# Recurrent attention loop: fp16 high/low split of the tanh tile for the energy matmuls, halved inverse-transform product, and separate history semaphores

A Trainium2 kernel in raw Bass, reviewed for correctness before it was run.

## The reference

~~~python
import numpy as np
import jax
import jax.numpy as jnp
def _softmax(x, axis=-1):
    return jax.nn.softmax(x, axis=axis)
def _gelu(x):
    return jax.nn.gelu(x, approximate=True)
def _silu(x):
    return jax.nn.silu(x)
def _sigmoid(x):
    return jax.nn.sigmoid(x)
def _layernorm(x, axis=-1, eps=1e-05):
    m = jnp.mean(x, axis=axis, keepdims=True)
    v = jnp.var(x, axis=axis, keepdims=True)
    return (x - m) / jnp.sqrt(v + eps)
def _scatter_add(tgt, idx, src, axis=0):
    return tgt.at[idx].add(src)
def _segment_sum(src, seg, n):
    return jax.ops.segment_sum(src, seg, n)
kernel_name = 'mk_xattn_ffn_d2_seqx_r8_8b6f01'
def setup_inputs(seed: int=0):
    np.random.seed(seed)
    _w = jnp.asarray
    def _rec_inputs():
        import jax
        import jax.numpy as jnp
        _rk = jax.random.key(seed)
        x = -0.0003929 + 0.9999 * jax.random.normal(jax.random.fold_in(_rk, 1), (4, 256, 512), jnp.float32)
        _lenS = 256 - jax.random.randint(jax.random.fold_in(_rk, 7), (4,), 0, max(1, 256 // 4) + 1, jnp.int32)
        _lenS2 = 64 - jax.random.randint(jax.random.fold_in(_rk, 8), (4,), 0, max(1, 64 // 4) + 1, jnp.int32)
        _ctx_1024P = jax.random.normal(jax.random.fold_in(_rk, 11), (4, 16, 128), jnp.float32)
        _ctx_1024c = jax.random.dirichlet(jax.random.fold_in(_rk, 511), 0.3 * jnp.ones((16,), jnp.float32), (4, 64))
        _ctx_1024t = jnp.einsum('bsk,bkd->bsd', _ctx_1024c, _ctx_1024P)
        _ctx_1024t = _ctx_1024t * jax.lax.rsqrt(jnp.mean(jnp.square(_ctx_1024t)) + 1e-12) * 0.953939
        ctx_1024 = -1.39393e-06 + 0.999914 * (_ctx_1024t + 0.3 * jax.random.normal(jax.random.fold_in(_rk, 611), (4, 64, 128), jnp.float32))
        _validS = jnp.arange(256)[None, :] < _lenS[:, None]
        _validS2 = jnp.arange(64)[None, :] < _lenS2[:, None]
        _causal = jnp.tril(jnp.ones((256, 256), dtype=bool))
        mask_SxS2_ff0 = jnp.where(jnp.ones((256, 64), dtype=bool), 0.0, -1000000000.0).astype(jnp.float32)
        return (x, ctx_1024, _lenS2, mask_SxS2_ff0)
    x, ctx_1024, _lenS2, mask_SxS2_ff0 = _rec_inputs()
    def _L0_xattn_setup():
        import math
        import jax, jax.numpy as jnp
        import numpy as np
        N_HEADS = 32
        N_KV_HEADS = 8
        N_REP = N_HEADS // N_KV_HEADS
        HEAD_DIM = 512 // N_HEADS
        key = jax.random.key(seed)
        kq, kk, kv = jax.random.split(key, 3)
        B, S, T = (2, 256, 256)
        q = jax.random.normal(kq, (B, S, N_HEADS * HEAD_DIM), dtype=jnp.float32)
        k = jax.random.normal(kk, (B, T, N_KV_HEADS * HEAD_DIM), dtype=jnp.float32)
        v = jax.random.normal(kv, (B, T, N_KV_HEADS * HEAD_DIM), dtype=jnp.float32)
        mask = jnp.zeros((S, T), dtype=jnp.float32)
        return {'q': q, 'k': k, 'v': v, 'start_pos': 0, 'mask': mask}
    _L0_xattn_all = _L0_xattn_setup()
    _L0_xattn_in = {k: v for k, v in _L0_xattn_all.items() if k in ()}
    del _L0_xattn_all
    def _L0_ffn_setup():
        import jax, jax.numpy as jnp
        import numpy as np
        H = 512
        I = 1792
        G = 128
        def dequant(q, s, g=G):
            O, In = q.shape
            return (q.reshape(O, In // g, g).astype(s.dtype) * s[:, :, None]).reshape(O, In)
        key = jax.random.key(seed)
        ks = jax.random.split(key, 7)
        x = jax.random.normal(ks[0], (2, 256, H), dtype=jnp.float32)
        def mk_qlinear(kq, ksc, out_d, in_d):
            q = jax.random.randint(kq, (out_d, in_d), -8, 8, dtype=jnp.int32)
            s = jax.random.uniform(ksc, (out_d, in_d // G), dtype=jnp.float32, minval=0.005, maxval=0.02)
            return (q, s)
        gate_q, gate_s = mk_qlinear(ks[1], ks[2], I, H)
        up_q, up_s = mk_qlinear(ks[3], ks[4], I, H)
        down_q, down_s = mk_qlinear(ks[5], ks[6], H, I)
        return {'x': x, 'gate_q': gate_q, 'gate_s': gate_s, 'up_q': up_q, 'up_s': up_s, 'down_q': down_q, 'down_s': down_s}
    _L0_ffn_all = _L0_ffn_setup()
    _L0_ffn_in = {k: v for k, v in _L0_ffn_all.items() if k in ('gate_q', 'gate_s', 'up_q', 'up_s', 'down_q', 'down_s')}
    del _L0_ffn_all
    def _L1_xattn_setup():
        import jax, jax.numpy as jnp
        import numpy as np
        from jax import lax
        B, T, L, H, C = (32, 64, 128, 64, 512)
        A, FCH, K = (64, 10, 101)
        def _sig(z):
            return jnp.tanh(z * 0.5) * 0.5 + 0.5
        key = jax.random.key(seed)
        ks = jax.random.split(key, 20)
        sc = 0.02
        n = lambda k, sh: jax.random.normal(k, sh, dtype=jnp.float32) * sc
        inp = {'hbatch': jax.random.normal(ks[0], (B, T, 2 * H), dtype=jnp.float32), 'targets': jax.random.normal(ks[1], (B, L, C), dtype=jnp.float32), 'L_sy': n(ks[2], (H, H)), 'L_gy_w': n(ks[3], (H, 2 * H)), 'L_gy_b': jnp.zeros((H,), jnp.float32), 'L_yy_w': n(ks[4], (C, H)), 'L_yy_b': jnp.zeros((C,), jnp.float32), 'L_ys': n(ks[5], (4 * H, C)), 'L_ss': n(ks[6], (4 * H, H)), 'L_gs_w': n(ks[7], (4 * H, 2 * H)), 'L_gs_b': jnp.zeros((4 * H,), jnp.float32), 'Wa_s': n(ks[8], (A, H)), 'Wa_h': n(ks[9], (A, 2 * H)), 'ba': jnp.zeros((A,), jnp.float32), 'conv_w': n(ks[10], (FCH, 1, K)), 'Wa_f': n(ks[11], (A, FCH)), 'va': n(ks[12], (A,)), 'lengths': jax.random.randint(ks[13], (B,), T // 2, T + 1)}
        return inp
    _L1_xattn_all = _L1_xattn_setup()
    _L1_xattn_in = {k: v for k, v in _L1_xattn_all.items() if k in ('L_sy', 'L_gy_w', 'L_gy_b', 'L_yy_w', 'L_yy_b', 'L_ys', 'L_ss', 'L_gs_w', 'L_gs_b', 'Wa_s', 'Wa_h', 'ba', 'conv_w', 'Wa_f', 'va')}
    del _L1_xattn_all
    def _L1_ffn_setup():
        import jax, jax.numpy as jnp
        import numpy as np
        NUM_EXPERTS = 16
        TOP_K = 2
        INTER = 56
        key = jax.random.key(seed)
        k1, k2, k3, k4, k5 = jax.random.split(key, 5)
        B, S, H = (4, 256, 512)
        scale = 0.02
        return {'hid': jax.random.normal(k1, (B, S, H), dtype=jnp.float32), 'gate_w': jax.random.normal(k2, (NUM_EXPERTS, H), dtype=jnp.float32) * scale, 'u': jax.random.normal(k3, (NUM_EXPERTS * INTER, H), dtype=jnp.float32) * scale, 'g': jax.random.normal(k4, (NUM_EXPERTS * INTER, H), dtype=jnp.float32) * scale, 'd': jax.random.normal(k5, (H, NUM_EXPERTS * INTER), dtype=jnp.float32) * scale}
    _L1_ffn_all = _L1_ffn_setup()
    _L1_ffn_in = {k: v for k, v in _L1_ffn_all.items() if k in ('gate_w', 'u', 'g', 'd')}
    del _L1_ffn_all
    return {'x': x, 'ctx_1024': ctx_1024, '_lenS2': _lenS2, 'mask_SxS2_ff0': mask_SxS2_ff0, 'L0_ffn_gate_q': _L0_ffn_in['gate_q'], 'L0_ffn_gate_s': _L0_ffn_in['gate_s'], 'L0_ffn_up_q': _L0_ffn_in['up_q'], 'L0_ffn_up_s': _L0_ffn_in['up_s'], 'L0_ffn_down_q': _L0_ffn_in['down_q'], 'L0_ffn_down_s': _L0_ffn_in['down_s'], 'L1_xattn_L_sy': _L1_xattn_in['L_sy'], 'L1_xattn_L_gy_w': _L1_xattn_in['L_gy_w'], 'L1_xattn_L_gy_b': _L1_xattn_in['L_gy_b'], 'L1_xattn_L_yy_w': _L1_xattn_in['L_yy_w'], 'L1_xattn_L_yy_b': _L1_xattn_in['L_yy_b'], 'L1_xattn_L_ys': _L1_xattn_in['L_ys'], 'L1_xattn_L_ss': _L1_xattn_in['L_ss'], 'L1_xattn_L_gs_w': _L1_xattn_in['L_gs_w'], 'L1_xattn_L_gs_b': _L1_xattn_in['L_gs_b'], 'L1_xattn_Wa_s': _L1_xattn_in['Wa_s'], 'L1_xattn_Wa_h': _L1_xattn_in['Wa_h'], 'L1_xattn_ba': _L1_xattn_in['ba'], 'L1_xattn_conv_w': _L1_xattn_in['conv_w'], 'L1_xattn_Wa_f': _L1_xattn_in['Wa_f'], 'L1_xattn_va': _L1_xattn_in['va'], 'L1_ffn_gate_w': _L1_ffn_in['gate_w'], 'L1_ffn_u': _L1_ffn_in['u'], 'L1_ffn_g': _L1_ffn_in['g'], 'L1_ffn_d': _L1_ffn_in['d']}
def reference(x, ctx_1024, _lenS2, mask_SxS2_ff0, L0_ffn_gate_q, L0_ffn_gate_s, L0_ffn_up_q, L0_ffn_up_s, L0_ffn_down_q, L0_ffn_down_s, L1_xattn_L_sy, L1_xattn_L_gy_w, L1_xattn_L_gy_b, L1_xattn_L_yy_w, L1_xattn_L_yy_b, L1_xattn_L_ys, L1_xattn_L_ss, L1_xattn_L_gs_w, L1_xattn_L_gs_b, L1_xattn_Wa_s, L1_xattn_Wa_h, L1_xattn_ba, L1_xattn_conv_w, L1_xattn_Wa_f, L1_xattn_va, L1_ffn_gate_w, L1_ffn_u, L1_ffn_g, L1_ffn_d):
    import jax
    import jax.numpy as jnp
    def _L0_xattn_ref(q, k, v, start_pos, mask):
        import math
        import jax, jax.numpy as jnp
        import numpy as np
        N_HEADS = 32
        N_KV_HEADS = 8
        N_REP = N_HEADS // N_KV_HEADS
        HEAD_DIM = 512 // N_HEADS
        b, s, _ = q.shape
        t = k.shape[1]
        xq = q.reshape(b, s, N_KV_HEADS, N_REP, HEAD_DIM)
        xk = k.reshape(b, t, N_KV_HEADS, HEAD_DIM)
        xv = v.reshape(b, t, N_KV_HEADS, HEAD_DIM)
        scores = jnp.einsum('bsgrd,btgd->bgrst', xq, xk) / math.sqrt(HEAD_DIM)
        scores = scores + mask
        probs = jax.nn.softmax(scores.astype(jnp.float32), axis=-1).astype(q.dtype)
        out = jnp.einsum('bgrst,btgd->bsgrd', probs, xv)
        return out.reshape(b, s, N_HEADS * HEAD_DIM)
    def _L0_ffn_ref(x, gate_q, gate_s, up_q, up_s, down_q, down_s):
        import jax, jax.numpy as jnp
        import numpy as np
        H = 512
        I = 1792
        G = 128
        def dequant(q, s, g=G):
            O, In = q.shape
            return (q.reshape(O, In // g, g).astype(s.dtype) * s[:, :, None]).reshape(O, In)
        Wg = dequant(gate_q, gate_s)
        Wu = dequant(up_q, up_s)
        Wd = dequant(down_q, down_s)
        gate_score = jax.nn.silu(jnp.einsum('bsh,ih->bsi', x, Wg))
        intermediate = gate_score * jnp.einsum('bsh,ih->bsi', x, Wu)
        return jnp.einsum('bsi,hi->bsh', intermediate, Wd)
    def _L1_xattn_ref(hbatch, targets, L_sy, L_gy_w, L_gy_b, L_yy_w, L_yy_b, L_ys, L_ss, L_gs_w, L_gs_b, Wa_s, Wa_h, ba, conv_w, Wa_f, va, lengths):
        import jax, jax.numpy as jnp
        import numpy as np
        from jax import lax
        B, T, L, H, C = (32, 64, 128, 64, 512)
        A, FCH, K = (64, 10, 101)
        def _sig(z):
            return jnp.tanh(z * 0.5) * 0.5 + 0.5
        Bx, Tx, D = hbatch.shape
        mask = jnp.arange(Tx)[None, :] < lengths[:, None]
        enc_proj = jnp.einsum('btd,ad->bta', hbatch, Wa_h)
        def step(carry, tgt):
            s, c, alpha = carry
            f = lax.conv_general_dilated(alpha, conv_w, (1,), 'SAME', dimension_numbers=('NCH', 'OIH', 'NCH'))
            e = jnp.einsum('a,bta->bt', va, jnp.tanh(enc_proj + (s @ Wa_s.T)[:, None, :] + jnp.einsum('bft,af->bta', f, Wa_f) + ba))
            e = jnp.where(mask, e, jnp.float32(-1e+30))
            alpha_new = jax.nn.softmax(e, axis=1)[:, None, :]
            g = jnp.einsum('bt,btd->bd', alpha_new[:, 0], hbatch)
            y = jnp.tanh(g @ L_gy_w.T + L_gy_b + s @ L_sy.T) @ L_yy_w.T + L_yy_b
            rec = tgt @ L_ys.T + s @ L_ss.T + g @ L_gs_w.T + L_gs_b
            ig, fg, cg, og = jnp.split(rec, 4, axis=1)
            c_next = _sig(fg) * c + _sig(ig) * jnp.tanh(cg)
            s_next = _sig(og) * jnp.tanh(c_next)
            return ((s_next, c_next, alpha_new), y)
        init = (jnp.zeros((Bx, L_sy.shape[0]), hbatch.dtype), jnp.zeros((Bx, L_sy.shape[0]), hbatch.dtype), jnp.zeros((Bx, 1, Tx), hbatch.dtype))
        _, ys = lax.scan(step, init, jnp.swapaxes(targets, 0, 1))
        return jnp.swapaxes(ys, 0, 1)
    def _L1_ffn_ref(hid, gate_w, u, g, d):
        import jax, jax.numpy as jnp
        import numpy as np
        NUM_EXPERTS = 16
        TOP_K = 2
        INTER = 56
        B, S, H = hid.shape
        x = hid.reshape(-1, H)
        bs = x.shape[0]
        logits = x @ gate_w.T
        probs = jax.nn.softmax(logits.astype(jnp.float32), axis=-1)
        vals, idx = jax.lax.top_k(probs, TOP_K)
        vals = vals / jnp.sum(vals, axis=-1, keepdims=True)
        rows = jnp.arange(bs)[:, None]
        w = jnp.zeros((bs, NUM_EXPERTS), dtype=jnp.float32).at[rows, idx].set(vals)
        w = w.astype(x.dtype)
        gate_out = (x @ g.T).reshape(bs, NUM_EXPERTS, INTER)
        up_out = (x @ u.T).reshape(bs, NUM_EXPERTS, INTER)
        h = jax.nn.silu(gate_out) * up_out
        d_r = d.reshape(H, NUM_EXPERTS, INTER)
        out = jnp.einsum('bei,hei,be->bh', h, d_r, w)
        return out.reshape(B, S, H)
    x = x + _L0_xattn_ref(_layernorm(x, axis=-1), ctx_1024, ctx_1024, 0, mask_SxS2_ff0)
    x = x + _L0_ffn_ref(_layernorm(x, axis=-1), L0_ffn_gate_q, L0_ffn_gate_s, L0_ffn_up_q, L0_ffn_up_s, L0_ffn_down_q, L0_ffn_down_s)
    x = x + _L1_xattn_ref(ctx_1024, _layernorm(x, axis=-1), L1_xattn_L_sy, L1_xattn_L_gy_w, L1_xattn_L_gy_b, L1_xattn_L_yy_w, L1_xattn_L_yy_b, L1_xattn_L_ys, L1_xattn_L_ss, L1_xattn_L_gs_w, L1_xattn_L_gs_b, L1_xattn_Wa_s, L1_xattn_Wa_h, L1_xattn_ba, L1_xattn_conv_w, L1_xattn_Wa_f, L1_xattn_va, _lenS2)
    x = x + _L1_ffn_ref(_layernorm(x, axis=-1), L1_ffn_gate_w, L1_ffn_u, L1_ffn_g, L1_ffn_d)
    return x
_drawn_inputs = setup_inputs
def setup_inputs(seed=0):
    import zlib
    import numpy as np
    out = dict(_drawn_inputs(seed))
    spreads = {'mask_SxS2_ff0': (0.0, 0.474),
     'L1_xattn_L_gy_b': (0.0, 0.8),
     'L1_xattn_L_yy_b': (0.0, 0.292),
     'L1_xattn_L_gs_b': (0.0, 0.8),
     'L1_xattn_ba': (0.0, 0.8)}
    factors = {'L1_xattn_L_sy': 8.0,
     'L1_xattn_L_gy_w': 8.0,
     'L1_xattn_L_yy_w': 7.746,
     'L1_xattn_L_ys': 8.0,
     'L1_xattn_L_ss': 8.0,
     'L1_xattn_L_gs_w': 8.0,
     'L1_xattn_Wa_s': 8.0,
     'L1_xattn_Wa_h': 8.0,
     'L1_xattn_conv_w': 23.55,
     'L1_xattn_Wa_f': 8.0,
     'L1_xattn_va': 8.0,
     'L1_ffn_gate_w': 8.0,
     'L1_ffn_u': 8.0,
     'L1_ffn_g': 8.0,
     'L1_ffn_d': 8.0}
    for name, (base, spread) in spreads.items():
        noise = np.random.default_rng([zlib.crc32(name.encode()), seed]).standard_normal(out[name].shape)
        drawn = base * np.exp(spread * noise) if base else spread * noise
        out[name] = jnp.asarray(drawn.astype(out[name].dtype))
    for name, factor in factors.items():
        out[name] = (out[name] * factor).astype(out[name].dtype)
    return out
~~~

## The kernel before

This version passed the check below.

Parts that the change does not touch are left out, as marked.

~~~python
from contextlib import ExitStack
import numpy as np
import concourse.bass as bass
from concourse import mybir
ALU = mybir.AluOpType
ACT = mybir.ActivationFunctionType
F32 = mybir.dt.float32
F16 = mybir.dt.float16
BF16 = mybir.dt.bfloat16
I32 = mybir.dt.int32
U32 = mybir.dt.uint32
AX = mybir.AxisListType
P = 128
B, S, H = 4, 256, 512
T, D = 64, 128
NCH = 2
CL = S // NCH
KT = H // P
HEADS, HD = 32, 16
I0, IT0 = 1792, 14
NE, EI = 16, 56
I1, IT1 = NE * EI, NE * EI // P
J = 64
KW = 101
FCH = 10
TH = T // 2
NF = T
BIG = 1.0e30
EPS = 1e-5
def shape_constants():
# ... lines 31 to 49 left out
    fwd4 = np.tile(fwd.T, (B, 1))
# ... lines 51 to 53 left out
    return {
# ... lines 55 to 60 left out
        "c_iota": np.tile(np.arange(NE, dtype=f32), (P, 1)),
        "c_time": np.tile(np.arange(T, dtype=f32), (B, 1)),
        "c_time2": np.stack([np.tile(np.arange(TH), B), np.tile(np.arange(TH, T), B)]).astype(f32),
        "c_gatescale": np.stack([np.where(np.arange(P) < J, 1.0, 2.0), np.ones(P)], 1).astype(f32),
        "c_batchsel": (bm[None] == four).astype(f32),
        "c_half_batch": np.concatenate([np.repeat(np.eye(2), B, 1), np.tile(-2 * BIG * (np.arange(B)[None] != four), (1, 2))]).astype(f32),
    }
def build(nc, a, out):
    with ExitStack() as ctx:
        def sb(name, shape, dt=F32):
            return ctx.enter_context(nc.sbuf_tensor(name, shape, dt))
        def sem(name):
            return ctx.enter_context(nc.semaphore(name))
# ... lines 74 to 104 left out
        ba2 = sb("ba2", [P, 1])
        lgsT = sb("lgsT", [P, 256])
        lgyT = sb("lgyT", [P, J])
        lssT = sb("lssT", [J, 256])
        lss3 = sb("lss3", [J, 3, 256], BF16)
        lsyT = sb("lsyT", [J, J])
        wasT = sb("wasT", [J, P])
        convw = sb("convw", [FCH, KW])
        wafT = sb("wafT", [FCH, J])
        va2 = sb("va2", [P, 1])
        vah = sb("vah", [P, 2, TH], BF16)
        vae = sb("vae", [P, 2, B])
        fwd = sb("fwd", [P, 2, P], F16)
        inv = sb("inv", [P, TH])
        ker = sb("ker", [KW, 3, P])
        u_sb = sb("u_sb", [KW, J])
        uh = sb("uh", [P, 2, P])
        enc = sb("enc", [P, P])
        enc3 = sb("enc3", [P, 3, P], BF16)
        hg = sb("hg", [P, 2, 256])
        hg3 = interT[:, 7:9, :].rearrange("p a n -> p (a n)").bitcast(BF16)[:, 0:1536].rearrange("p (j h g) -> p j h g", j=3, h=2)
        hy = sb("hy", [P, 2, J])
        onesb = sb("onesb", [P, P], BF16)
        lens = sb("lens", [B, 1], I32)
        lens2 = sb("lens2", [2, B], I32)
        lensf = sb("lensf", [B, 1])
        lens2f = sb("lens2f", [2, B])
        time = sb("time", [B, T])
        time2 = sb("time2", [2, P])
        bsel_f = sb("bsel_f", [B, P])
        etl_f = sb("etl_f", [2 + B, P])
        etr_f = sb("etr_f", [2 + B, 8])
        bsel = sb("bsel", [B, P], BF16)
        maskb = sb("maskb", [B, T], BF16)
        etl = sb("etl", [2 + B, P], BF16)
        etr = sb("etr", [2 + B, 8], BF16)
        bgy = sb("bgy", [J, 1])
        th = interT[:, 6, 0:P]
        nmx = sb("nmx", [P, 1])
        eh = sb("eh", [P, 8], F16)
        el = sb("el", [P, 8], F16)
        ex = sb("ex", [P, 2, 8])
        rinv = sb("rinv", [P, 2, B])
        g1 = sb("g1", [P, 8])
        gat = sb("gat", [P, 8])
        rs = sb("rs", [P, 8])
        ahn = sb("ahn", [P, 8])
        sh = sb("sh", [J, B], F16)
        sl = sb("sl", [J, B], F16)
        qv = krep[:, 0, :, :].rearrange("p b t -> p (b t)").rearrange("p (i b t) -> p i b t", i=2, b=B)
        tfi = sb("tfi", [J, 8])
        xs = sb("xs", [J, 2, 12])
        ab = sb("ab", [J, 8])
        tc_sb = sb("tc_sb", [J, B])
        s2 = sb("s2", [J, 2, B])
        gwT = sb("gwT", [P, KT, NE])
        probs = sb("probs", [P, 2, NE])
# ... lines 162 to 170 left out
        uT = reuse[0:J + 1, S * 12:S * 12 + B * CL].rearrange("p (b l) -> p b l", b=B)
        ahist2 = ahist.rearrange("p (i two) b -> p i two b", two=2)
        shist2 = shist.rearrange("p (i two) b -> p i two b", two=2)
        rin2 = rin[:].rearrange("p (i two) b -> p i two b", two=2)
        bank = [ctx.enter_context(nc.psum_tensor(f"bank{i}", [P, 512], F32)) for i in range(8)]
        nw = KT * I0
# ... lines 177 to 180 left out
        w1g = wbig[:, 0:m1].rearrange("p (k o) -> p k o", k=KT)
        w1u = wbig[:, m1:2 * m1].rearrange("p (k o) -> p k o", k=KT)
        w1d = wbig[:, 2 * m1:2 * m1 + IT1 * H].rearrange("p (k o) -> p k o", k=IT1)
        lyy = wbig[0:J + 1, 3 * m1 + I1:3 * m1 + I1 + H]
        expert = wbig[0:NE, 3 * m1:3 * m1 + I1]
        wT = wbig[0:NE, 3 * m1 + I1 + H:3 * m1 + I1 + H + B * CL]
        names = """vareps_ready mv_ready rstd_ready x_in attn_in w0_in sc_in rec_in setup_in w1_in fin_in out_done
            gdeq_in ln_ready tr_done xT_ready chain pchain achain
            kbd_ready score_done score_read sub_done exp_done pt_done pt_copied av_done attn_done
            deq0 deq1 gu_done th_done inter_done down_done x_added
            rec_done rin_ready
            vbd_zero setup_v setup_mm setup_ps setup_cp setup_a mask_ready scale_ready
            pre_done th_s eb_done et_done mx_ready eh_ready ex_ready el_ready ah_done hg_done rinv_ready ahn_ready
            prod_ready g_ready q_ready tg_ready ab_ready c_ready tc_ready s_ready sh_ready sl_ready sp_done
            hist_done part_ready
            y_done u_ready yy_done lg_done lgx_ready pe_exp wsel_ready wt_done wT_ready""".split()
        s = {n: sem("s_" + n) for n in names}
        w_sc = [sem(f"s_scl{i}") for i in range(2)]
        w_in = [sem(f"s_w{i}") for i in range(3)]
        x_in = [sem(f"s_x{i}") for i in range(2)]
        block = ctx.enter_context(nc.Block())
        SETUP = 25
        DPART = [(0, 3), (3, 6), (6, 9), (9, 12), (12, 14)]
        @block.sync
        def _(sp):
            for c in range(NCH):
                sp.dma_start(x_sb[:, c * B:(c + 1) * B, :], a["x"][:, c * CL:(c + 1) * CL, :].rearrange("b p h -> p b h")).then_inc(x_in[c], 16)
# ... lines 208 to 219 left out
            for n in range(8 + len(DPART)):
# ... lines 221 to 225 left out
                else:
                    i0, i1 = DPART[n - 8]
                    sp.dma_start(sscale[:, n % 2, 0:(i1 - i0) * H],
                                 a["down_sT"][i0:i1, :].rearrange("g h -> (g h)").unsqueeze(0).partition_broadcast(P)).then_inc(w_sc[n % 2], 16)
            sp.dma_start(lys[:], a["LysT"].rearrange("(k p) o -> p k o", p=P)).then_inc(s["rec_in"], 16)
            sp.dma_start(gbias[:], a["gsb2"]).then_inc(s["rec_in"], 16)
# ... lines 232 to 258 left out
        def _(pool):
            nc.gpsimd.memset(vbd[:], 0.0).then_inc(s["pchain"], 1)
            nc.gpsimd.memset(onesb[:], 1.0)
            nc.gpsimd.memset(minus_half[:], -0.5)
            pool.wait_ge(s["pchain"], 1)
            nc.gpsimd.memset(vbd[0:T, :, :, 16:17], 1.0).then_inc(s["pchain"], 1)
            pool.wait_ge(s["pchain"], 2)
            nc.gpsimd.memset(vbd[T:P, :, :, 33:34], 1.0).then_inc(s["vbd_zero"], 1)
            def rstd_of(n):
                pool.wait_ge(s["mv_ready"], n + 1)
                nc.gpsimd.tensor_scalar(vareps[:], mv[:, n % 2, 1:2], EPS, None, ALU.add).then_inc(s["vareps_ready"], 1)
                pool.wait_ge(s["vareps_ready"], n + 1)
                nc.gpsimd.tensor_tensor(rstd[:, n % 2, :], vareps[:], minus_half[:], ALU.pow).then_inc(s["rstd_ready"], 1)
            pool.wait_ge(s["attn_in"], 16 * 12)
            for k in range(NCH * B):
                b = k % B
                rstd_of(12 * (k // B) + b)
                for kt in range(KT):
# ... lines 277 to 279 left out
                    nc.gpsimd.tensor_tensor(
                        kbd[:, n % 2, :].rearrange("p (h t) -> p h t", h=8),
                        krep[:, kt, b, :].unsqueeze(1).broadcast_to([P, 8, T]),
                        headsel[:].unsqueeze(2).broadcast_to([P, 8, T]), ALU.mult).then_inc(s["kbd_ready"], 1)
                if b == B - 1:
                    for j in range(B, 3 * B):
# ... lines 286 to 289 left out
            nc.gpsimd.tensor_scalar(lsyT[:], lsyT[:], 0.5, None, ALU.mult)
            nc.gpsimd.tensor_scalar(wasT[:], wasT[:], 0.5, None, ALU.mult)
            nc.gpsimd.tensor_scalar(lgsT[:, J:2 * J], lgsT[:, J:2 * J], 2.0, None, ALU.mult).then_inc(s["scale_ready"], 1)
            nc.gpsimd.memset(xs[:], 0.0)
            nc.gpsimd.memset(s2[:], 0.0).then_inc(s["s_ready"], 1)
            nc.gpsimd.memset(sh[:], 0.0)
            nc.gpsimd.memset(sl[:], 0.0).then_inc(s["sl_ready"], 1)
            nc.gpsimd.memset(vah[:], 0.0)
            nc.gpsimd.memset(vae[:], 0.0).then_inc(s["pchain"], 1)
            pool.wait_ge(s["deq0"], 8 + len(DPART))
            pool.wait_ge(s["pchain"], 3)
            nc.gpsimd.memset(uT[J:J + 1, :, :], 1.0).then_inc(s["pchain"], 1)
            pool.wait_ge(s["pchain"], 4)
            nc.gpsimd.tensor_copy(vah[0:J, 0, :], va2[0:J, 0:1].broadcast_to([J, TH]))
            nc.gpsimd.tensor_copy(vae[0:J, 0, :], va2[0:J, 0:1].broadcast_to([J, B])).then_inc(s["pchain"], 1)
            pool.wait_ge(s["pchain"], 5)
            nc.gpsimd.tensor_copy(vah[J:P, 1, :], va2[J:P, 0:1].broadcast_to([J, TH]))
            nc.gpsimd.tensor_copy(vae[J:P, 1, :], va2[J:P, 0:1].broadcast_to([J, B])).then_inc(s["setup_v"], 1)
            pool.wait_ge(s["setup_v"], 1)
            nc.gpsimd.tensor_copy(identb[:], ident[:]).then_inc(s["hist_done"], 4)
            with pool.Fori(0, S // 2) as i:
                for par in range(2):
                    l = i * 2 + par
                    pool.wait_ge(s["s_ready"], l + 1)
                    nc.gpsimd.tensor_copy(shist2[:, bass.ds(i, 1), par, :], s2[:, par:par + 1, :]).then_inc(s["hist_done"], 1)
                    pool.wait_ge(s["rinv_ready"], l + 1)
                    nc.gpsimd.tensor_tensor(ahist2[:, bass.ds(i, 1), par, :].rearrange("p one (o b) -> p (one o) b", o=2),
                                            ex[:, par, :].rearrange("p (o b) -> p o b", o=2),
                                            rinv[:, par:par + 1, :].broadcast_to([P, 2, B]), ALU.mult).then_inc(s["hist_done"], 1)
            for n in range(6 * B, 8 * B):
                rstd_of(n)
        @block.vector
        def _(dve):
            chain = [0]
            def link(ins):
                chain[0] += 1
                ins.then_inc(s["chain"], 1)
                dve.wait_ge(s["chain"], chain[0])
            def layernorm(n, k):
                if n >= 2:
                    dve.wait_ge(s["tr_done"], n - 1)
# ... lines 331 to 334 left out
                nc.vector.tensor_scalar(xn[:, q, :], x_sb[:, k, :], mv[:, q, 0:1], rstd[:, q, 0:1],
                                        ALU.subtract, ALU.mult).then_inc(s["ln_ready"], 1)
            def attention(k):
                c = k // B
                for kt in range(KT):
# ... lines 340 to 349 left out
                    link(ins)
                    nc.vector.tensor_tensor(v, v, sc_max.unsqueeze(2).broadcast_to([P, 8, T]), ALU.subtract).then_inc(s["sub_done"], 1)
                dve.wait_ge(s["av_done"], k + 1)
                for h in range(2):
# ... lines 354 to 361 left out
                dve.wait_ge(s["chain"], chain[0])
            def dequantise():
                for n in range(8 + len(DPART)):
                    dve.wait_ge(w_in[min(n // 4, 2)], 16)
# ... lines 366 to 369 left out
                    else:
                        i0, i1 = DPART[n - 8]
                        w = wd[:, i0:i1, :].rearrange("p k o -> p (k o)")
                        sc_ap = sscale[:, n % 2, 0:(i1 - i0) * H]
                    nc.vector.tensor_tensor(w, w.bitcast(I32), sc_ap, ALU.mult).then_inc(s["deq0"], 1)
            def swiglu(base, tiles, expert_weights):
                for it in range(tiles):
                    n = base + it
# ... lines 378 to 382 left out
                    if expert_weights:
                        link(nc.vector.scalar_tensor_tensor(act_sb[:, q, :], act_sb[:, q, :], 0.5, bank[4 + q][:], ALU.mult, ALU.mult))
                        nc.vector.tensor_tensor(interT[:, it, :], act_sb[:, q, :], bank[q][:], ALU.mult).then_inc(s["inter_done"], 1)
                    else:
                        nc.vector.scalar_tensor_tensor(interT[:, it, :], act_sb[:, q, :], 0.5, bank[4 + q][:], ALU.mult, ALU.mult).then_inc(s["inter_done"], 1)
            added = [0]
            def add_residual(k, bk, ready, count):
                dve.wait_ge(ready, count)
                added[0] += 1
                nc.vector.tensor_tensor(x_sb[:, k, :], x_sb[:, k, :], bk[:], ALU.add).then_inc(s["x_added"], 1)
                dve.wait_ge(s["x_added"], added[0])
            for c in range(NCH):
# ... lines 395 to 400 left out
                for b in range(B):
                    layernorm(12 * c + 4 + b, c * B + b)
                swiglu(c * IT0, IT0, False)
                for b in range(B):
                    add_residual(c * B + b, bank[6 + b % 2], s["down_done"], c * B + b + 1)
# ... lines 406 to 408 left out
            link(nc.vector.tensor_copy(lens2f[:], lens2[:]))
            nc.vector.tensor_scalar(maskb[:], time[:], lensf[:, 0:1], -BIG, ALU.is_ge, ALU.mult)
            link(nc.vector.tensor_tensor(time2[:].rearrange("p (b t) -> p b t", b=B), time2[:].rearrange("p (b t) -> p b t", b=B),
                                         lens2f[:].unsqueeze(2).broadcast_to([2, B, TH]), ALU.is_ge))
            link(nc.vector.tensor_scalar(etl_f[0:2, :], time2[:], -BIG, None, ALU.mult))
            nc.vector.tensor_copy(etl[:], etl_f[:])
            nc.vector.tensor_copy(etr[:], etr_f[:])
            nc.vector.tensor_copy(bsel[:], bsel_f[:]).then_inc(s["mask_ready"], 1)
            def in_parts(dst, src):
                for j in range(3):
                    link(nc.vector.tensor_copy(dst[:, j], src))
                    if j < 2:
                        link(nc.vector.tensor_tensor(src, src, dst[:, j], ALU.subtract))
            dve.wait_ge(s["scale_ready"], 1)
            in_parts(lss3[:], lssT[:])
            dve.wait_ge(s["setup_cp"], 2)
            in_parts(enc3[:], enc[:])
            in_parts(hg3, hg[:])
            nc.vector.tensor_copy(mv[0:1, 0, 0:1], mv[0:1, 0, 1:2]).then_inc(s["part_ready"], 1)
            def by_half(ap):
                return ap.rearrange("p (o b) -> p o b", o=2)
            with dve.Fori(0, S // 2) as i:
                for par in range(2):
                    l = i * 2 + par
                    norm = rinv[:, par:par + 1, :].broadcast_to([P, 2, B])
                    dve.wait_ge(s["sp_done"], l + 1)
                    nc.vector.tensor_tensor(rs[:].unsqueeze(1), bank[6][:, 0:8].unsqueeze(1), rin2[:, bass.ds(i, 1), par, :], ALU.add)
                    dve.wait_ge(s["eb_done"], l + 1)
                    nc.vector.tensor_reduce(nmx[:], bank[2][:, 0:T], AX.X, ALU.max, negate=True).then_inc(s["mx_ready"], 1)
                    dve.wait_ge(s["ex_ready"], l + 1)
                    nc.vector.tensor_tensor(el[:], ex[:, par, :], eh[:], ALU.subtract).then_inc(s["el_ready"], 1)
                    dve.wait_ge(s["ah_done"], l + 1)
                    nc.vector.reciprocal(rinv[:, par, :], bank[5][:, 8:12]).then_inc(s["rinv_ready"], 1)
                    dve.wait_ge(s["rinv_ready"], l + 1)
                    nc.vector.tensor_tensor(by_half(ahn[:]), by_half(bank[5][:, 0:8]), norm, ALU.mult).then_inc(s["ahn_ready"], 1)
                    dve.wait_ge(s["hg_done"], l + 1)
                    nc.vector.tensor_tensor(by_half(g1[:]), by_half(bank[4][:, 0:8]), norm, ALU.mult).then_inc(s["prod_ready"], 1)
                    dve.wait_ge(s["prod_ready"], l + 1)
                    nc.vector.tensor_tensor(gat[:], g1[:], rs[:], ALU.add).then_inc(s["g_ready"], 1)
                    dve.wait_ge(s["ahn_ready"], l + 1)
                    nc.vector.tensor_tensor(qv.rearrange("p i b t -> p (i b) t"), inv[:].unsqueeze(1).broadcast_to([P, 8, TH]),
                                            ahn[:].unsqueeze(2).broadcast_to([P, 8, TH]), ALU.mult).then_inc(s["q_ready"], 1)
                    dve.wait_ge(s["tg_ready"], l + 1)
                    nc.vector.scalar_tensor_tensor(ab[:], tfi[:], 1.0, xs[:, par, 0:8], ALU.add, ALU.mult).then_inc(s["ab_ready"], 1)
                    dve.wait_ge(s["ab_ready"], l + 1)
                    nc.vector.scalar_tensor_tensor(xs[:, 1 - par, 0:4], ab[:, 0:4], 0.5, ab[:, 4:8], ALU.mult, ALU.add).then_inc(s["c_ready"], 1)
                    dve.wait_ge(s["hist_done"], 2 * l + 4)
                    dve.wait_ge(s["tc_ready"], l + 1)
                    nc.vector.scalar_tensor_tensor(s2[:, 1 - par, :], xs[:, par, 8:12], 1.0, tc_sb[:], ALU.add, ALU.mult).then_inc(s["s_ready"], 1)
                    dve.wait_ge(s["s_ready"], l + 2)
                    nc.vector.tensor_copy(sh[:], s2[:, 1 - par, :]).then_inc(s["sh_ready"], 1)
                    dve.wait_ge(s["sh_ready"], l + 1)
                    nc.vector.tensor_tensor(sl[:], s2[:, 1 - par, :], sh[:], ALU.subtract).then_inc(s["sl_ready"], 1)
            for c in range(NCH):
                for b in range(B):
                    k = c * B + b
                    add_residual(k, bank[6 + b % 2], s["yy_done"], k + 1)
                    layernorm(24 + k, k)
                for b in range(B):
                    k = c * B + b
                    q = k % 2
                    dve.wait_ge(s["lg_done"], k + 1)
                    link(nc.vector.tensor_reduce(small[:, q, 0:1], bank[2 + q][:, 0:NE], AX.X, ALU.max, negate=True))
                    nc.vector.tensor_copy(small[:, q, 1:2], small[:, q, 0:1]).then_inc(s["lgx_ready"], 1)
                    dve.wait_ge(s["pe_exp"], k + 1)
                    link(nc.vector.max(top8[:, q, :], probs[:, q, :]))
                    nc.vector.tensor_scalar(small[:, q, 2:3], top8[:, q, 0:1], top8[:, q, 1:2], None, ALU.add)
                    link(nc.vector.max_index(idx8[:, q, :], top8[:, q, :], probs[:, q, :]))
                    link(nc.vector.reciprocal(small[:, q, 3:4], small[:, q, 2:3]))
                    link(nc.vector.tensor_copy(idxf[:, q, :], idx8[:, q, 0:2]))
                    link(nc.vector.tensor_scalar(top8[:, q, 0:2], top8[:, q, 0:2], small[:, q, 3:4], None, ALU.mult))
                    for j in range(2):
                        ins = nc.vector.tensor_scalar(wsel[:, q, j, :], iota[:], idxf[:, q, j:j + 1], top8[:, q, j:j + 1], ALU.is_equal, ALU.mult)
                    link(ins)
                    if k >= 2:
# ... lines 484 to 491 left out
        def _(act):
            def copy_xT(n, b):
                act.wait_ge(s["tr_done"], n + 1)
                nc.scalar.activation(xT[:, :, b * CL:(b + 1) * CL], bank[n % 2][:].rearrange("p (k t) -> p k t", k=KT), ACT.Copy).then_inc(s["xT_ready"], 1)
            def attention(k):
                for kt in range(KT):
                    act.wait_ge(s["sub_done"], k * KT + kt + 1)
                    nc.scalar.activation(sc[:, kt, :], sc[:, kt, :], ACT.Exp).then_inc(s["exp_done"], 1)
                for g in range(4):
                    n = 4 * k + g
                    act.wait_ge(s["pt_done"], n + 1)
                    nc.scalar.activation(pT[:, n % 2, :], bank[4 + n % 2][:], ACT.Copy).then_inc(s["pt_copied"], 1)
            def tanh_gate(base, tiles):
                for it in range(tiles):
                    n = base + it
                    act.wait_ge(s["gu_done"], n + 1)
                    if n >= 2:
                        act.wait_ge(s["inter_done"], n - 1)
                    nc.scalar.activation(tanh_sb[:, n % 2, :], bank[2 + n % 2][:], ACT.Tanh, scale=0.5).then_inc(s["th_done"], 1)
            for c in range(NCH):
                for b in range(B):
# ... lines 513 to 521 left out
                if c == 0:
                    act.wait_ge(s["rec_in"], 48)
                    for gp in range(2):
                        last = nc.scalar.activation(gbias[:, gp:gp + 1], gbias[:, gp:gp + 1], ACT.Copy, scale=gscale[:, gp:gp + 1])
                    last.then_inc(s["achain"], 1)
                    act.wait_ge(s["achain"], 1)
                for gp in range(2):
# ... lines 529 to 532 left out
            act.wait_ge(s["setup_mm"], 1)
            act.wait_ge(s["setup_in"], 16 * SETUP)
            nc.scalar.activation(u_sb[:], bank[0][0:KW, 0:J], ACT.Copy).then_inc(s["setup_cp"], 1)
            act.wait_ge(s["setup_mm"], 2)
            nc.scalar.activation(enc[:], bank[1][:, 0:P], ACT.Identity, bias=ba2[:, 0:1])
            nc.scalar.activation(hg[:], bank[2][:].rearrange("p (h g) -> p h g", h=2), ACT.Copy)
            nc.scalar.activation(hy[:], bank[3][:, 0:P].rearrange("p (h g) -> p h g", h=2), ACT.Copy)
            nc.scalar.activation(uh[:], bank[4][:, 0:256].rearrange("p (h g) -> p h g", h=2), ACT.Copy).then_inc(s["setup_cp"], 1)
            with act.Fori(0, S // 2) as i:
                for par in range(2):
                    l = i * 2 + par
                    act.wait_ge(s["pre_done"], l + 1)
                    nc.scalar.activation(th, bank[par][:, 0:P], ACT.Tanh).then_inc(s["th_s"], 1)
                    act.wait_ge(s["et_done"], l + 1)
                    act.wait_ge(s["mx_ready"], l + 1)
                    nc.scalar.activation(eh[:], bank[3][:, 0:8], ACT.Exp, bias=nmx[:, 0:1]).then_inc(s["eh_ready"], 1)
                    nc.scalar.activation(ex[:, par, :], bank[3][:, 0:8], ACT.Exp, bias=nmx[:, 0:1]).then_inc(s["ex_ready"], 1)
                    act.wait_ge(s["g_ready"], l + 1)
                    nc.scalar.activation(xs[:, par, 4:12], gat[J:P, :], ACT.Tanh, scale=0.5)
                    nc.scalar.activation(tfi[:], gat[0:J, :], ACT.Tanh, scale=0.5).then_inc(s["tg_ready"], 1)
                    act.wait_ge(s["c_ready"], l + 1)
                    nc.scalar.activation(tc_sb[:], xs[:, 1 - par, 0:4], ACT.Tanh, scale=0.5).then_inc(s["tc_ready"], 1)
            act.wait_ge(s["fin_in"], 48)
            for c in range(NCH):
                act.wait_ge(s["y_done"], c + 1)
                if c > 0:
                    act.wait_ge(s["yy_done"], B * c)
                nc.scalar.activation(uT[0:J, :, :], bank[4][0:J, :].rearrange("p (l b) -> p b l", b=B),
                                     ACT.Tanh, bias=bgy[:, 0:1]).then_inc(s["u_ready"], 1)
                for b in range(B):
                    if c > 0 and b == 0:
# ... lines 564 to 574 left out
        def _(pe):
            mm = nc.tensor.matmul
            def transposes(n):
                pe.wait_ge(s["ln_ready"], n + 1)
                if n >= 2:
                    pe.wait_ge(s["xT_ready"], n - 1)
                for kt in range(KT):
                    last = nc.tensor.transpose(bank[n % 2][:, kt * P:(kt + 1) * P], xn[:, n % 2, kt * P:(kt + 1) * P], ident[:])
                last.then_inc(s["tr_done"], 1)
            def attention(k, n_ln):
                b = k % B
                pe.wait_ge(s["xT_ready"], n_ln + 1)
                for kt in range(KT):
                    n = k * KT + kt
                    pe.wait_ge(s["kbd_ready"], n + 1)
                    if n >= 2:
                        pe.wait_ge(s["sub_done"], n - 1)
                    mm(bank[2 + n % 2][:], xT[:, kt, b * CL:(b + 1) * CL], kbd[:, n % 2, :], start=True, stop=True).then_inc(s["score_done"], 1)
                for g in range(5):
                    if g < 4:
# ... lines 595 to 598 left out
                        for j in range(4):
                            last = nc.tensor.transpose(bank[4 + n % 2][:, j * P:(j + 1) * P], sc[:, g, j * P:(j + 1) * P], ident[:])
                        last.then_inc(s["pt_done"], 1)
                    if g >= 1:
                        n = 4 * k + g - 1
                        pe.wait_ge(s["pt_copied"], n + 1)
                        for j in range(4):
                            p = 4 * (g - 1) + j
                            last = mm(bank[6 + p // 8][:, (p % 8) * 34:(p % 8) * 34 + 34], pT[:, n % 2, j * P:(j + 1) * P],
                                      vbd[:, b, p // 2, :], start=True, stop=True)
                last.then_inc(s["av_done"], 1)
            def gate_up(base, tiles, g, u, weights):
                for it in range(tiles):
                    n = base + it
# ... lines 613 to 616 left out
                    for w, bk in ((g, bank[2 + n % 2]), (u, bank[4 + n % 2])):
                        for kt in range(KT):
                            last = mm(bk[:], w[:, kt, it * P:(it + 1) * P], xT[:, kt, :], start=(kt == 0), stop=(kt == KT - 1))
                    last.then_inc(s["gu_done"], 1)
            added = [0]
            def down(base_inter, tiles, w, base_add):
                for b in range(B):
                    if b == 0:
# ... lines 625 to 627 left out
                    for it in range(tiles):
                        last = mm(bank[6 + b % 2][:], interT[:, it, b * CL:(b + 1) * CL], w[:, it, :], start=(it == 0), stop=(it == tiles - 1))
                    last.then_inc(s["down_done"], 1)
            pe.wait_ge(s["attn_in"], 16 * 12)
            for c in range(NCH):
# ... lines 633 to 648 left out
                for gp in range(2):
                    for kt in range(KT):
                        last = mm(bank[4 + gp][:], lys[:, kt, gp * P:(gp + 1) * P], xT[:, kt, :], start=(kt == 0), stop=(kt == KT - 1))
                    last.then_inc(s["rec_done"], 1)
            pe.wait_ge(s["setup_in"], 16 * SETUP)
            pe.wait_ge(s["scale_ready"], 1)
            pe.wait_ge(s["setup_v"], 1)
            pe.wait_ge(s["mask_ready"], 1)
            pe.wait_ge(s["rin_ready"], 4)
            mm(bank[0][0:KW, 0:J], convw[:], wafT[:], start=True, stop=True).then_inc(s["setup_mm"], 1)
            for h in range(2):
                mm(bank[1][h * J:(h + 1) * J, 0:P], wahT[:], ctxT[:, h, :], start=True, stop=True)
# ... lines 661 to 663 left out
            for hi in range(2):
                for ho in range(2):
                    last = mm(bank[4][:, hi * P + ho * J:hi * P + ho * J + J], ker[:, hi - ho + 1, :], u_sb[:], start=True, stop=True)
            last.then_inc(s["setup_mm"], 1)
            pe.wait_ge(s["part_ready"], 1)
            pe.wait_ge(s["hist_done"], 4)
            def masks():
                mm(bank[2][:, 0:T], bsel[:], maskb[:], start=True, stop=False, skip_group_check=True)
                mm(bank[3][:, 0:8], etl[:], etr[:], start=True, stop=False, skip_group_check=True)
            def context_part(par):
                for j in range(3):
                    mm(bank[par][:, 0:P], identb[:], enc3[:, j, :], start=(j == 0), stop=False, skip_group_check=True)
            masks()
            context_part(0)
            with pe.Fori(0, S // 2) as i:
                for par in range(2):
                    l = i * 2 + par
                    pe.wait_ge(s["s_ready"], l + 1)
                    mm(bank[par][:, 0:P], wasT[:], s2[:, par, :].unsqueeze(2).broadcast_to([J, B, TH]),
                       start=False, stop=True, skip_group_check=True).then_inc(s["pre_done"], 1)
                    pe.wait_ge(s["sl_ready"], l + 1)
                    for gp in range(2):
                        for j, st in ((0, sh), (1, sh), (2, sh), (0, sl), (1, sl)):
                            last = mm(bank[6][:, 4 * gp:4 * gp + 4], lss3[:, j, gp * P:(gp + 1) * P], st[:],
                                      start=(j == 0 and st is sh), stop=(j == 1 and st is sl))
                    last.then_inc(s["sp_done"], 1)
                    context_part(1 - par)
                    pe.wait_ge(s["th_s"], l + 1)
                    thb = th.bitcast(BF16).rearrange("p (n two) -> p n two", two=2)
                    for b in range(B):
                        for h in range(2):
                            last = mm(bank[2][b * TH:(b + 1) * TH, h * TH:(h + 1) * TH], vah[:, h, :], thb[:, b * TH:(b + 1) * TH, 1],
                                      start=False, stop=True, skip_group_check=True)
                    last.then_inc(s["eb_done"], 1)
                    mm(bank[3][:, 0:8], th, vae[:], start=False, stop=True, skip_group_check=True).then_inc(s["et_done"], 1)
                    pe.wait_ge(s["eh_ready"], l + 1)
                    def gates(parts, e, first, final):
                        for gp in range(2):
                            for j in parts:
                                for h in range(2):
                                    ins = mm(bank[4][:, 4 * gp:4 * gp + 4], hg3[:, j, h, gp * P:(gp + 1) * P], e[:, 4 * h:4 * h + 4],
                                             start=(first and gp == 0 and j == 0 and h == 0), stop=final, skip_group_check=True)
                        return ins
                    gates((0, 1, 2), eh, True, False)
                    for j in range(2):
                        mm(bank[5][:, 0:8], fwd[:, j, :], eh[:], start=(j == 0), stop=False, skip_group_check=True)
                    for h in range(2):
                        mm(bank[5][:, 8:12], onesb[:], eh[:, 4 * h:4 * h + 4], start=False, stop=False, skip_group_check=True)
                    pe.wait_ge(s["el_ready"], l + 1)
                    mm(bank[5][:, 0:8], fwd[:, 0, :], el[:], start=False, stop=True, skip_group_check=True)
                    for h in range(2):
                        last = mm(bank[5][:, 8:12], onesb[:], el[:, 4 * h:4 * h + 4], start=False, stop=True, skip_group_check=True)
                    last.then_inc(s["ah_done"], 1)
                    gates((0, 1), el, False, True).then_inc(s["hg_done"], 1)
                    masks()
                    pe.wait_ge(s["q_ready"], l + 1)
                    for h in range(2):
                        mm(bank[1 - par][:, 0:P], uh[:, h, :], qv[:, h, :, :], start=False, stop=False, skip_group_check=True)
            pe.wait_ge(s["hist_done"], 2 * S + 4)
            pe.wait_ge(s["fin_in"], 48)
            pe.wait_ge(s["w1_in"], 96)
            for c in range(NCH):
                for h in range(2):
                    mm(bank[4][0:J, :], hy[:, h, :], ahist[:, c * CL:(c + 1) * CL, 4 * h:4 * h + 4], start=(h == 0), stop=False)
                mm(bank[4][0:J, :], lsyT[:], shist[:, c * CL:(c + 1) * CL, :], start=False, stop=True).then_inc(s["y_done"], 1)
                pe.wait_ge(s["u_ready"], c + 1)
                for b in range(B):
                    k = c * B + b
                    pe.wait_ge(s["x_added"], 2 * B + 2 * B * c + max(b - 1, 0))
                    mm(bank[6 + b % 2][:], uT[:, b, :], lyy[:], start=True, stop=True).then_inc(s["yy_done"], 1)
                for b in range(B):
                    transposes(24 + c * B + b)
                pe.wait_ge(s["xT_ready"], 24 + c * B + B)
                for b in range(B + 1):
                    k = c * B + b
                    if b < B:
                        if k >= 2:
                            pe.wait_ge(s["pe_exp"], k - 1)
                        for kt in range(KT):
                            last = mm(bank[2 + k % 2][:, 0:NE], xT[:, kt, b * CL:(b + 1) * CL], gwT[:, kt, :], start=(kt == 0), stop=(kt == KT - 1))
                        last.then_inc(s["lg_done"], 1)
                    if b >= 1:
                        k -= 1
# ... lines 747 to 753 left out
def kernel(**inputs):
# ... lines 755 to 779 left out
    aps = {k[2:]: nc.dram_tensor(k, v.shape, mybir.dt.from_np(v.dtype), kind="ExternalInput").ap() for k, v in arrays.items()}
    out = nc.dram_tensor("d_out", (B, S, H), F32, kind="ExternalOutput").ap()
# ... lines 782 to 785 left out
~~~

## The change

The change shortens the critical path of the 256-step recurrent loop. The fp32 energy matmul becomes five two-byte matmuls: tanh is written once as fp16 and once as fp32, VectorE forms the fp16 remainder, and `vae` is split into three bf16 parts before the loop. The product for the next step's convolution is made in two halves so that PE can start on the first and the gate sum can go out between them. The state-history copy gets its own semaphore, and the fp16 state is computed directly instead of being copied from `s2`.

~~~diff
--- before.py
+++ after.py
@@ -113,8 +113,9 @@
         wafT = sb("wafT", [FCH, J])
         va2 = sb("va2", [P, 1])
         vah = sb("vah", [P, 2, TH], BF16)
         vae = sb("vae", [P, 2, B])
+        vae3 = sb("vae3", [P, 3, 2 * B], BF16)
         fwd = sb("fwd", [P, 2, P], F16)
         inv = sb("inv", [P, TH])
         ker = sb("ker", [KW, 3, P])
         u_sb = sb("u_sb", [KW, J])
@@ -139,8 +140,10 @@
         etl = sb("etl", [2 + B, P], BF16)
         etr = sb("etr", [2 + B, 8], BF16)
         bgy = sb("bgy", [J, 1])
         th = interT[:, 6, 0:P]
+        th_hi = interT[:, 6, P:P + P // 2].bitcast(F16)
+        th_lo = interT[:, 6, 2 * P:2 * P + P // 2].bitcast(F16)
         nmx = sb("nmx", [P, 1])
         eh = sb("eh", [P, 8], F16)
         el = sb("el", [P, 8], F16)
         ex = sb("ex", [P, 2, 8])
@@ -189,10 +192,10 @@
             kbd_ready score_done score_read sub_done exp_done pt_done pt_copied av_done attn_done
             deq0 deq1 gu_done th_done inter_done down_done x_added
             rec_done rin_ready
             vbd_zero setup_v setup_mm setup_ps setup_cp setup_a mask_ready scale_ready
-            pre_done th_s eb_done et_done mx_ready eh_ready ex_ready el_ready ah_done hg_done rinv_ready ahn_ready
-            prod_ready g_ready q_ready tg_ready ab_ready c_ready tc_ready s_ready sh_ready sl_ready sp_done
+            pre_done th_s th_full th_lo_ready eb_done et_done mx_ready eh_ready ex_ready el_ready ah_done hg_done rinv_ready ahn_ready
+            prod_ready g_ready q0_ready q1_ready kept tg_ready ab_ready c_ready tc_ready s_ready sh_ready sl_ready sp_done
             hist_done part_ready
             y_done u_ready yy_done lg_done lgx_ready pe_exp wsel_ready wt_done wT_ready""".split()
         s = {n: sem("s_" + n) for n in names}
         w_sc = [sem(f"s_scl{i}") for i in range(2)]
@@ -310,9 +313,9 @@
             with pool.Fori(0, S // 2) as i:
                 for par in range(2):
                     l = i * 2 + par
                     pool.wait_ge(s["s_ready"], l + 1)
-                    nc.gpsimd.tensor_copy(shist2[:, bass.ds(i, 1), par, :], s2[:, par:par + 1, :]).then_inc(s["hist_done"], 1)
+                    nc.gpsimd.tensor_copy(shist2[:, bass.ds(i, 1), par, :], s2[:, par:par + 1, :]).then_inc(s["kept"], 1)
                     pool.wait_ge(s["rinv_ready"], l + 1)
                     nc.gpsimd.tensor_tensor(ahist2[:, bass.ds(i, 1), par, :].rearrange("p one (o b) -> p (one o) b", o=2),
                                             ex[:, par, :].rearrange("p (o b) -> p o b", o=2),
                                             rinv[:, par:par + 1, :].broadcast_to([P, 2, B]), ALU.mult).then_inc(s["hist_done"], 1)
@@ -420,8 +423,10 @@
                     if j < 2:
                         link(nc.vector.tensor_tensor(src, src, dst[:, j], ALU.subtract))
             dve.wait_ge(s["scale_ready"], 1)
             in_parts(lss3[:], lssT[:])
+            dve.wait_ge(s["setup_v"], 1)
+            in_parts(vae3[:], vae[:].rearrange("p h b -> p (h b)"))
             dve.wait_ge(s["setup_cp"], 2)
             in_parts(enc3[:], enc[:])
             in_parts(hg3, hg[:])
             nc.vector.tensor_copy(mv[0:1, 0, 0:1], mv[0:1, 0, 1:2]).then_inc(s["part_ready"], 1)
@@ -429,35 +434,38 @@
                 return ap.rearrange("p (o b) -> p o b", o=2)
             with dve.Fori(0, S // 2) as i:
                 for par in range(2):
                     l = i * 2 + par
-                    norm = rinv[:, par:par + 1, :].broadcast_to([P, 2, B])
                     dve.wait_ge(s["sp_done"], l + 1)
                     nc.vector.tensor_tensor(rs[:].unsqueeze(1), bank[6][:, 0:8].unsqueeze(1), rin2[:, bass.ds(i, 1), par, :], ALU.add)
+                    dve.wait_ge(s["th_full"], l + 1)
+                    nc.vector.tensor_tensor(th_lo, th, th_hi, ALU.subtract).then_inc(s["th_lo_ready"], 1)
                     dve.wait_ge(s["eb_done"], l + 1)
                     nc.vector.tensor_reduce(nmx[:], bank[2][:, 0:T], AX.X, ALU.max, negate=True).then_inc(s["mx_ready"], 1)
                     dve.wait_ge(s["ex_ready"], l + 1)
                     nc.vector.tensor_tensor(el[:], ex[:, par, :], eh[:], ALU.subtract).then_inc(s["el_ready"], 1)
                     dve.wait_ge(s["ah_done"], l + 1)
                     nc.vector.reciprocal(rinv[:, par, :], bank[5][:, 8:12]).then_inc(s["rinv_ready"], 1)
                     dve.wait_ge(s["rinv_ready"], l + 1)
-                    nc.vector.tensor_tensor(by_half(ahn[:]), by_half(bank[5][:, 0:8]), norm, ALU.mult).then_inc(s["ahn_ready"], 1)
+                    nc.vector.tensor_tensor(by_half(ahn[:]), by_half(bank[5][:, 0:8]), rinv[:, par:par + 1, :].broadcast_to([P, 2, B]), ALU.mult).then_inc(s["ahn_ready"], 1)
                     dve.wait_ge(s["hg_done"], l + 1)
-                    nc.vector.tensor_tensor(by_half(g1[:]), by_half(bank[4][:, 0:8]), norm, ALU.mult).then_inc(s["prod_ready"], 1)
+                    nc.vector.tensor_tensor(by_half(g1[:]), by_half(bank[4][:, 0:8]), rinv[:, par:par + 1, :].broadcast_to([P, 2, B]), ALU.mult).then_inc(s["prod_ready"], 1)
+                    def spread(h):
+                        return nc.vector.tensor_tensor(qv[:, h, :, :], inv[:].unsqueeze(1).broadcast_to([P, B, TH]),
+                                                       ahn[:, 4 * h:4 * h + 4].unsqueeze(2).broadcast_to([P, B, TH]), ALU.mult)
+                    dve.wait_ge(s["ahn_ready"], l + 1)
+                    spread(0).then_inc(s["q0_ready"], 1)
                     dve.wait_ge(s["prod_ready"], l + 1)
                     nc.vector.tensor_tensor(gat[:], g1[:], rs[:], ALU.add).then_inc(s["g_ready"], 1)
-                    dve.wait_ge(s["ahn_ready"], l + 1)
-                    nc.vector.tensor_tensor(qv.rearrange("p i b t -> p (i b) t"), inv[:].unsqueeze(1).broadcast_to([P, 8, TH]),
-                                            ahn[:].unsqueeze(2).broadcast_to([P, 8, TH]), ALU.mult).then_inc(s["q_ready"], 1)
+                    spread(1).then_inc(s["q1_ready"], 1)
+                    dve.wait_ge(s["kept"], l + 1)
                     dve.wait_ge(s["tg_ready"], l + 1)
                     nc.vector.scalar_tensor_tensor(ab[:], tfi[:], 1.0, xs[:, par, 0:8], ALU.add, ALU.mult).then_inc(s["ab_ready"], 1)
                     dve.wait_ge(s["ab_ready"], l + 1)
                     nc.vector.scalar_tensor_tensor(xs[:, 1 - par, 0:4], ab[:, 0:4], 0.5, ab[:, 4:8], ALU.mult, ALU.add).then_inc(s["c_ready"], 1)
-                    dve.wait_ge(s["hist_done"], 2 * l + 4)
                     dve.wait_ge(s["tc_ready"], l + 1)
                     nc.vector.scalar_tensor_tensor(s2[:, 1 - par, :], xs[:, par, 8:12], 1.0, tc_sb[:], ALU.add, ALU.mult).then_inc(s["s_ready"], 1)
-                    dve.wait_ge(s["s_ready"], l + 2)
-                    nc.vector.tensor_copy(sh[:], s2[:, 1 - par, :]).then_inc(s["sh_ready"], 1)
+                    nc.vector.scalar_tensor_tensor(sh[:], xs[:, par, 8:12], 1.0, tc_sb[:], ALU.add, ALU.mult).then_inc(s["sh_ready"], 1)
                     dve.wait_ge(s["sh_ready"], l + 1)
                     nc.vector.tensor_tensor(sl[:], s2[:, 1 - par, :], sh[:], ALU.subtract).then_inc(s["sl_ready"], 1)
             for c in range(NCH):
                 for b in range(B):
@@ -541,9 +549,10 @@
             with act.Fori(0, S // 2) as i:
                 for par in range(2):
                     l = i * 2 + par
                     act.wait_ge(s["pre_done"], l + 1)
-                    nc.scalar.activation(th, bank[par][:, 0:P], ACT.Tanh).then_inc(s["th_s"], 1)
+                    nc.scalar.activation(th_hi, bank[par][:, 0:P], ACT.Tanh).then_inc(s["th_s"], 1)
+                    nc.scalar.activation(th, bank[par][:, 0:P], ACT.Tanh).then_inc(s["th_full"], 1)
                     act.wait_ge(s["et_done"], l + 1)
                     act.wait_ge(s["mx_ready"], l + 1)
                     nc.scalar.activation(eh[:], bank[3][:, 0:8], ACT.Exp, bias=nmx[:, 0:1]).then_inc(s["eh_ready"], 1)
                     nc.scalar.activation(ex[:, par, :], bank[3][:, 0:8], ACT.Exp, bias=nmx[:, 0:1]).then_inc(s["ex_ready"], 1)
@@ -688,15 +697,19 @@
                                       start=(j == 0 and st is sh), stop=(j == 1 and st is sl))
                     last.then_inc(s["sp_done"], 1)
                     context_part(1 - par)
                     pe.wait_ge(s["th_s"], l + 1)
-                    thb = th.bitcast(BF16).rearrange("p (n two) -> p n two", two=2)
                     for b in range(B):
                         for h in range(2):
-                            last = mm(bank[2][b * TH:(b + 1) * TH, h * TH:(h + 1) * TH], vah[:, h, :], thb[:, b * TH:(b + 1) * TH, 1],
+                            last = mm(bank[2][b * TH:(b + 1) * TH, h * TH:(h + 1) * TH], vah[:, h, :], th_hi[:, b * TH:(b + 1) * TH],
                                       start=False, stop=True, skip_group_check=True)
                     last.then_inc(s["eb_done"], 1)
-                    mm(bank[3][:, 0:8], th, vae[:], start=False, stop=True, skip_group_check=True).then_inc(s["et_done"], 1)
+                    for j in range(3):
+                        mm(bank[3][:, 0:8], th_hi, vae3[:, j, :], start=False, stop=False, skip_group_check=True)
+                    pe.wait_ge(s["th_lo_ready"], l + 1)
+                    for j in range(2):
+                        last = mm(bank[3][:, 0:8], th_lo, vae3[:, j, :], start=False, stop=(j == 1), skip_group_check=True)
+                    last.then_inc(s["et_done"], 1)
                     pe.wait_ge(s["eh_ready"], l + 1)
                     def gates(parts, e, first, final):
                         for gp in range(2):
                             for j in parts:
@@ -715,12 +728,13 @@
                         last = mm(bank[5][:, 8:12], onesb[:], el[:, 4 * h:4 * h + 4], start=False, stop=True, skip_group_check=True)
                     last.then_inc(s["ah_done"], 1)
                     gates((0, 1), el, False, True).then_inc(s["hg_done"], 1)
                     masks()
-                    pe.wait_ge(s["q_ready"], l + 1)
                     for h in range(2):
+                        pe.wait_ge(s[f"q{h}_ready"], l + 1)
                         mm(bank[1 - par][:, 0:P], uh[:, h, :], qv[:, h, :, :], start=False, stop=False, skip_group_check=True)
-            pe.wait_ge(s["hist_done"], 2 * S + 4)
+            pe.wait_ge(s["hist_done"], S + 4)
+            pe.wait_ge(s["kept"], S)
             pe.wait_ge(s["fin_in"], 48)
             pe.wait_ge(s["w1_in"], 96)
             for c in range(NCH):
                 for h in range(2):
~~~

## The check

The check is the build for the chip, then a run in the instruction-level simulator with its race detector on. The run must end, and the outputs must be finite and agree with the reference within bounds. The ways it can end:

A. it passes
B. a data race: two accesses to the same memory (SBUF, PSUM or DRAM) that nothing orders, a PSUM bank conflict among them
C. a semaphore race: a wait that different increments can meet, or an increment or clear that is not ordered with a wait and can change what the wait sees
D. deadlock or hang: instructions wait on each other for ever, whether the build finds the cycle, the simulator stops, or the run times out
E. NaN or inf turns up in an output or on the way
F. wrong values: finite, but they differ from the reference by more than the check allows
G. a read of memory that was never written or still holds another tile's data, or an access out of bounds
H. the build refuses the kernel: no space, an operand or instruction that the hardware rules do not allow, or a check of the builder such as low-precision accumulation
I. the chip stops the program with an error

## The review, before the run

**History semaphores.** This area carries the most risk. The old wait `hist_done >= 2*l + 4` showed that both Pool instructions of trip l-1 had finished. The new wait is `kept >= l + 1`, and only the `shist2` copy of trip l increments `kept`.
- For `s2[:, 1 - par]`, the Pool read at l-1 needs only `kept >= l`, so it is covered.
- `rinv[:, par]` and `ex[:, par]` are read by Pool's `ahist2` product at l and rewritten at l+2. That product precedes the copy of l+1 in Pool order. VectorE waits for `kept >= l+2` at trip l+1, before it writes `rinv` at l+2. ScalarE rewrites `ex` only after `mx_ready >= l+3`.
- This rests on in-order completion on Pool. The passing version already relies on it: the `vah[J:P]` copy has no increment and is covered by the later `setup_v`.
- Counts: `hist_done` ends at 4 + 256 = `S + 4`, and `kept` ends at 256 = `S`.
- Pool cannot reach copy l+1 before `s_ready` is l+2, which VectorE raises after its `kept` wait. There is no cycle, and no other increment can satisfy the wait.

**tanh tiles.** `th` is fp32 columns 0:128 of `interT` row 6, `th_hi` occupies 128:192 and `th_lo` 256:320. They are disjoint and inside 512. Each bitcast gives 128 fp16 elements.
- PSUM `bank[par]` is now read twice by ScalarE, and `th_s` covers only the first read. The second goes `th_full`, then VectorE, then `th_lo_ready`. PE waits on that before `context_part` overwrites the bank at l+1.
- ScalarE rewrites `th_hi` and `th` after `pre_done` of the next trip. By then PE has finished the energy matmuls and has waited for VectorE's subtraction.
- `th_lo` is rewritten after `th_full >= l+1`, and ScalarE reaches that only after `et_done >= l`.
- Bank 3 is read only after `et_done`, which now sits on the last `th_lo` matmul. `masks()` still follows `el_ready`.

**Setup.** `vae3` is built after `setup_v`, and PE reads it after `part_ready`. After `scale_ready`, which VectorE has already waited for, Pool's path to `setup_v` needs only `deq0` = 13 from VectorE, which was raised long before, so the new wait cannot deadlock. `vae` is consumed in place but has no later reader.

**Halved product.** `spread(0)` waits for `ahn_ready`, and `spread(1)` follows it on the same engine. PE's reads of `qv` at l-1 precede `sp_done` at l, which VectorE waits for first. `gat` still waits for `prod_ready`, which also covers `rs`. Shapes are [P, 4, 32] on all three operands.

**Direct `sh`.** It uses the same expression as `s2`, rounded once to fp16. The wait on `sh_ready` covers the earlier `s2` write, as `prod_ready` covers `rs`. PE's reads of the old `sh` end at `sp_done`. `xs` and `tc_sb` are rewritten only after later VectorE increments.

**Numerics.** fp16 high plus low leaves about 2^-25 absolute error in tanh. Three bf16 parts carry about 24 bits of `vae`, and the dropped `th_lo` × third-part term is near 2^-28. The maximum from `th_hi` is only a softmax shift, equal over a batch's rows, so it cancels. Mixed bf16/fp16 operands already occur in `lss3` × `sh` and `hg3` × `eh`. On accumulation, the Trainium skill's PSUM page says a matmul without `first_mm` adds where the bit is set, and `masks()` sets those bits over all of bank 3's eight columns.

**Build.** There are four more semaphores. `vae3` takes 48 bytes per partition in an SBUF that looks tight, since `th`, `hg3` and `qv` are all aliased onto other tensors.

**Least trusted.** The free SBUF space and any hidden alias of `interT` row 6 depend on omitted lines. Next is the implicit coverage of the `ahist2` read by `kept`.

Chances: A 86%, B 4%, C 1%, D 1%, E 1%, F 2%, G 1%, H 4%, I 0%.
Forecast: A

## The result

The version passed the check.

## Which parts matter

Each of these was run through the same check:

- the change without its part at lines 455 to 545 (from `dve.wait_ge(s["hist_done"], 2 * l + 4)`) of the kernel before: produced NaN or inf ("NonfiniteError: interT has 63 nan elements, 1.5380859375%")

## Why

The version passed, and one run with a part left out failed. That run kept everything except lines 455 to 545 of the kernel before. VectorE therefore kept the old `hist_done` wait and the old `sh` copy, and ScalarE kept the single `th` write that raises `th_s`.

**The write of `th_hi`.** The tool reported 63 NaN elements in `interT`, 1.5380859375%, so the operand it examined had 4096 elements. That is 128 partitions by 32 columns, the shape of `th_hi[:, b * TH:(b + 1) * TH]`. The full `th` and `th_hi` tiles would have 16384.
- In that variant `th_s` still rose, but nothing had written `th_hi`, so PE read what the bytes held before.
- Those bytes are not fresh: `swiglu` writes whole rows `interT[:, it, :]` for `it` up to 13, row 6 among them. Finite fp32 words read as fp16 pairs give NaN wherever a half has all exponent bits set and a nonzero fraction. If the low halves are roughly random, about one element in 64 is NaN, or 64 of 4096, which matches 63.
- In the full change, `nc.scalar.activation(th_hi, bank[par][:, 0:P], ACT.Tanh).then_inc(s["th_s"], 1)` ties the increment to the write of exactly these bytes, and PE waits for it.

By counting, the same variant would also have hung: `th_full` is never raised, and `hist_done >= 2 * l + 4` asks for 8 at l = 2 when at most 7 can exist. NaN was reported first.

**The second tanh read and the remainder.** The fp32 write raises `th_full`, VectorE subtracts and raises `th_lo_ready`, and PE waits for that before the two `th_lo` matmuls. PE next writes `bank[par]` at `context_part` of the next trip, after that wait. Had VectorE waited on `th_s` instead, the subtraction could have run beside the write of `th` (not run).

**The smaller history wait.** Pool's order is copy of l, product of l, copy of l+1. VectorE passes `dve.wait_ge(s["kept"], l + 1)` at trip l+1 with `kept` at l+2 or more, so, with Pool completing in order, the product of l has finished before `rinv[:, par]` and `ex[:, par]` are rewritten at l+2. The same wait protects `s2[:, 1 - par]`, read by the copy of l-1.

The totals after 256 trips are 4 + 256 = 260 for `hist_done` and 256 for `kept`. These are exactly `S + 4` and `S` in PE's final waits. Leaving the old final wait of 2 * 256 + 4 = 516 would have hung PE (not run).

**The halved product.** `q0_ready` and `q1_ready` each rise once a trip, and PE waits for each just before the matmul that reads that half. PE's reads of the previous `qv` come before `sp_done`, which VectorE waits for at the top of the trip.

**Numbers.** An fp16 high part, an fp16 remainder and three bf16 parts of `vae` replace the fp32 product, with only the smallest cross term dropped. The maximum taken from the `th_hi` energies is only a softmax shift.

The evidence does not settle the margin of the comparison or any gain in time. It does not show which other lines are needed one by one: the `kept` wait, the direct `sh` and the split `qv` were not left out singly. The one variant shown left out the direct `sh` together with the `th_hi` write and the removal of the old `hist_done` wait, and it still had the `kept` wait and the split `qv`.

## On a chip

The `ahist2` reads of `rinv` and `ex` are ordered before the rewrite two trips later only through the later `kept` increment. The Trainium skill's GPSIMD page says each core takes its next instruction after its share of the last and that completion needs all eight cores, which supports this order, but no chip run is shown. The accuracy of the chip's tanh and exp against the simulator's over 256 dependent trips is also open, and nothing shown measures it for this kernel.

## The review in hindsight

The forecast was right. What decided it was following each changed semaphore to its users: `hist_done` ending at `S + 4` and `kept` at `S`, Pool order standing in for the missing wait on the product, and the chain `th_full`, `th_lo_ready`, `context_part` for the second read of `bank[par]`. The pass also answers the place trusted least, the SBUF space and any hidden alias of row 6.

There is one omission, which did not affect the forecast. The tanh section says the tiles "are disjoint and inside 512" and orders their rewrites, but never says what lies under `th_hi` before trip 0. The printed `swiglu` line shows old fp32 data there, and the run with a part left out shows that some of it reads as NaN in fp16. The low chance given to E was right, since `th_s` on the `th_hi` write closes this read.

## What to carry to other kernels

When a tile is carved by `bitcast` out of a buffer that already held other data, check that the semaphore the reader waits on shows the write of exactly those bytes finished, for instance because that write or a later compute instruction of the engine that writes them raises it. Finite fp32 leftovers can read as NaN in fp16, as the run that left out the ScalarE `th_hi` write among other lines indicates. The operand size implied by the count and percentage in a NaN message, divided into partitions and columns, can point to the operand that was read. When one counter is split into two, recount every wait on the old one, the waits after the loop included.
